# A change to a kernel

A Trainium2 kernel in raw Bass. Each change is traced through the code before it is run; then its result is given, and at the end why.

## The inputs

The reference program's inputs, by name, type and shape:

~~~text
x: float32 [8, 256, 512]
ctx_2048: float32 [8, 256, 512]
L0_attn_Wq: float32 [512, 2048]
L0_attn_Wk: float32 [512, 512]
L0_attn_Wv: float32 [512, 512]
L0_attn_Wo: float32 [2048, 512]
L0_attn_bo: float32 [512]
L0_xattn_ssm_kernel: float32 [32, 512]
L0_xattn_D: float32 [32]
L0_ffn_w_gate_up: float32 [4096, 512]
L0_ffn_w_proj: float32 [512, 2048]
~~~

## The kernel

This version passes the check below. Parts that the changes do not touch are left out, as marked.

~~~python
import itertools
from contextlib import ExitStack
import concourse.bass as bass
import numpy as np
from concourse import mybir
F32 = mybir.dt.float32
F16 = mybir.dt.float16
BF16 = mybir.dt.bfloat16
I32 = mybir.dt.int32
U16 = mybir.dt.uint16
ALU = mybir.AluOpType
ACT = mybir.ActivationFunctionType
# ... lines 13 to 16 left out
B, S, D = 8, 256, 512
# ... lines 18 to 24 left out
UNITS = K_UNITS + NG
LATE = 3
EARLY = UNITS - LATE
# ... lines 28 to 68 left out
def decoder_layer(nc, x, ctx_pairs, wq, wk, wv, wo, bo, kern, dcoef, w_gu, w_p, rope_cos, rope_sin, key_bias, query_bias,
# ... lines 70 to 84 left out
    with ExitStack() as stack:
# ... lines 86 to 90 left out
        bank = stack.enter_context(nc.psum_tensor("bank", [P, 8, 512], F32))
# ... lines 92 to 154 left out
                guT = sb2a("guT", [P, DB, 2 * HID], BF16)
                pT = sb2a("pT", [P, HB, D], BF16)
                out_planes = sb2a("out_planes", [P, TT, 2, LB, P], U16)
                token_planes = sb2a("token_planes", [P, TT, 2, D], U16)
                out_rows = sb2a("out_rows", [P, TT, D])
            with ExitStack() as p3:
                sb3 = sb_in(p3)
                outT16 = outT[:].bitcast(U16)
                stage = hbuf[:, TT:, :].rearrange("p a d -> p (a d)").rearrange("p (l s) -> p l s", l=LB)
                hid = sb3("hid", [P, 2, HB, S])
                hn_hi = sb3("hn_hi", [P, HB, S], F16)
                silu = sb3("silu", [P, 2, 2 * S])
                odd_halves = sb3("odd_halves", [P, 2 * DB, S], F16)
                token_halves = sb3("token_halves", [P, TT, 2, D], F16)
                sqsum = sb3("sqsum", [P, 2, 2 * S])
                sumT = sb3("sumT", [P, S])
                mean = sb3("mean", [P, S // SQ])
                rms = sb3("rms", [P, S // SQ])
                rmsT = sb3("rmsT", [P, S])
                ones = sb3("ones", [P, P])
                square = toep[:, 0:2, :]
                pairs = cpair[:].rearrange("p a c n -> p (a c n)").bitcast(F16)
                even_hi, even_lo = [pairs[:, v * DB * S:(v + 1) * DB * S].rearrange("p (k s) -> p k s", k=DB) for v in range(2)]
                even_halves = pairs[:, 0:2 * DB * S].rearrange("p (k s) -> p k s", k=2 * DB)
                h3_halves = (even_halves, odd_halves)
                h3_hi, h3_lo = (even_hi, odd_halves[:, 0:DB]), (even_lo, odd_halves[:, DB:])
                tail_hi, tail_lo = [guT[:, k, :].bitcast(F16).rearrange("p (c s) -> p c s", c=HB) for k in range(2)]
                hn_lo = kv[:].rearrange("p a c n -> p (a c n)").bitcast(F16)[:, 0:HB * S].rearrange("p (c s) -> p c s", c=HB)
        hT_hi, hT_lo = hT_halves[:, 0:DB], hT_halves[:, DB:]
        row_halves = parts[:, RING - 1].rearrange("p a h s -> p (a h s)").bitcast(F16).rearrange("p (i v d) -> p i v d", i=TT, v=2)
        wq_raw = region_o[:].rearrange("p (c k n) -> p c k n", c=Q_PIECES, k=DB)
        wo_parts = region_o[:].bitcast(F16).rearrange("p (c v r n) -> p c v r n", v=2, c=O_PIECES, n=D)
        wo_hi = [wo_parts[:, c, 0] for c in range(O_PIECES)]
        wo_lo = [wo_parts[:, c, 1] for c in range(O_PIECES)]
        wo_slots = region_o[:].rearrange("p (c r n) -> p c r n", c=O_PIECES, n=D)
        wo_raw = ([wo_slots[:, c + O_SHIFT] for c in range(O_PIECES - O_SHIFT)]
                  + [wffn[:, 2 * c + 2:2 * c + 4, :] for c in range(O_SHIFT)])
        wk_raw = region_c[:, 0:DB * KV].rearrange("p (k n) -> p k n", k=DB)
        wv_raw = region_c[:, DB * KV:2 * DB * KV].rearrange("p (k n) -> p k n", k=DB)
        scores_end = 3 * REP * CAUSAL
        sc = region_c[:, 0:scores_end].rearrange("p (n c) -> p n c", n=3)
        rsumT = region_c[:, scores_end + S:]
        sc_first = sc[:, :, 0:REP * S].rearrange("p n (h s) -> p n h s", h=REP)
        sc_second = sc[:, :, REP * S:].rearrange("p n (h s) -> p n h s", h=REP)
        bias_rows = slice(2 * HALF, 2 * HALF + BIAS_ROWS)
        biased = slice(0, 2 * HALF + BIAS_ROWS)
        key_bias_s = xres[:, 0, 0:S // 2].bitcast(F16)
        kpad = ctx_lo[0:HM, CB // 2:].rearrange("p c s -> p (c s)").bitcast(F32)[:, 0:P + D]
        early_squares = ctx_hi[:, CB // 2:].rearrange("p c s -> p (c s)").bitcast(F32).rearrange("p (n c) -> p n c", c=P)
        wo_square, wo_ones = wffn[:, 0, 0:P], wffn[:, 0, P:2 * P]
        wffn_parts = wffn[:].rearrange("p t n -> p (t n)").bitcast(BF16).rearrange("p (v t n) -> p v t n", v=2, t=WQT)
        w_by, w_ternary = wffn_parts[:, 0], wffn_parts[:, 1]
        CUT_SLOT, LAST_IN_CUT = 2, 5
        HALVES = (slice(0, WQT // 2), slice(WQT // 2, WQT))
        cut_from = CUT_SLOT * REP * CAUSAL
        w_cut = region_c[:, cut_from:cut_from + WQT * 512 // 2].bitcast(BF16).rearrange("p (t n) -> p t n", t=WQT)
        def value_half(t, g, v):
# ... lines 212 to 218 stand in the diff
        k_first, k_later = slice(NH * DH, NH * DH + KV // K_UNITS), slice(NH * DH + KV // K_UNITS, NH * DH + KV)
        v_cols = slice(NH * DH + KV, NH * DH + 2 * KV)
        WEIGHTS = {
            I_K: (wk_raw[:, :, first_keys], w_hi[:, :, k_first], w_lo[:, :, k_first]),
            I_V: (wv_raw, w_hi[:, :, v_cols], w_lo[:, :, v_cols]),
            **{n: (wq_raw[:, c], w_hi[:, :, cols], w_lo[:, :, cols]) for c, (n, cols) in enumerate(zip(I_Q, q_cols))},
        }
        BY_ROWS = range(I_K + 1, I_O)
        WO_BY_MAX, WO_BY_ROWS = (0, 1, 3), (6, 7, 2, 4, 5)
        def square_and_ones(n):
            return (early_squares[:, n], early_squares[:, SCALES]) if n != I_O else (wo_square, wo_ones)
        key_bias_in = sem("key_bias_in")
        bo_in = sem("bo_in")
        ident_in = sem("ident_in")
        rope_in = sem("rope_in")
        kern_in = sem("kern_in")
        w_in = [sem(f"w_in{n}") for n in range(2 + Q_PIECES)]
        wo_in = [sem(f"wo_in{n}") for n in range(O_PIECES)]
        xin_in = sem("xin_in")
        xres_in = sem("xres_in")
        wffn_in = sem("wffn_in")
        wpiece_done = sem("wpiece_done")
        wo_row_summed = sem("wo_row_summed")
        wmax_done = sem("wmax_done")
        squared = sem("squared")
        row_summed = sem("row_summed")
        row_squared = sem("row_squared")
        top_filled = sem("top_filled")
        wscale_step = sem("wscale_step")
        w_hi_done = sem("w_hi_done")
        w_lo_done = sem("w_lo_done")
        later_keys_hi_done = sem("later_keys_hi_done")
        later_keys_lo_done = sem("later_keys_lo_done")
        wo_hi_done = sem("wo_hi_done")
        wo_lo_done = sem("wo_lo_done")
        undo_done = sem("undo_done")
        kpad_step = sem("kpad_step")
        kpad_stored = sem("kpad_stored")
        fills = sem("fills")
        ln_step = sem("ln_step")
        var_done = sem("var_done")
        rstd_done = sem("rstd_done")
        ln_done = sem("ln_done")
        t_filled = sem("t_filled")
        hT_hi_done = sem("hT_hi_done")
        hT_lo_done = sem("hT_lo_done")
        hT_in = sem("hT_in")
        v_filled = sem("v_filled")
        unit_filled = sem("unit_filled")
        unit_turned = sem("unit_turned")
        unit_summed = sem("unit_summed")
        unit_hi_done = sem("unit_hi_done")
        unit_lo_done = sem("unit_lo_done")
        unit_stored = [sem(f"unit_stored{n}") for n in range(2)]
        unit_in = [sem(f"unit_in{n}") for n in range(UNITS)]
        v_ready = sem("v_ready")
# ... lines 275 to 289 left out
        wo_filled = sem("wo_filled")
        wo_undone = sem("wo_undone")
        x2_ready = sem("x2_ready")
        x2_mv_done = sem("x2_mv_done")
        x2_stored = sem("x2_stored")
        w_rounded = sem("w_rounded")
        quant_step = sem("quant_step")
        spread_done = sem("spread_done")
        quant_stored = sem("quant_stored")
        x2r_in = [sem(f"x2r_in{n}") for n in range(2)]
        tern_in = sem("tern_in")
        qT_free = sem("qT_free")
        qT_last_free = sem("qT_last_free")
        h2_done = sem("h2_done")
        t2_filled = sem("t2_filled")
        qT_done = sem("qT_done")
        toep_in = [sem(f"toep_in{p}") for p in range(AHEAD)]
        kv_ready = sem("kv_ready")
        y_filled = sem("y_filled")
        y_first_filled = sem("y_first_filled")
        y_free = sem("y_free")
        halved = sem("halved")
        mix_done = sem("mix_done")
        ones_done = sem("ones_done")
        first_staged = sem("first_staged")
        first_mixed = sem("first_mixed")
        staged = sem("staged")
        to_filled = sem("to_filled")
        planes_done = sem("planes_done")
        planes_in = sem("planes_in")
        rows_done = sem("rows_done")
        x3_done = sem("x3_done")
        h3_done = sem("h3_done")
        t3_filled = sem("t3_filled")
        h3_hi_done = sem("h3_hi_done")
        h3_lo_done = sem("h3_lo_done")
        h3_in = sem("h3_in")
        up_filled = sem("up_filled")
        silu_done = sem("silu_done")
        hid_done = sem("hid_done")
        square_done = sem("square_done")
        sqsum_done = sem("sqsum_done")
        sqsum_joined = sem("sqsum_joined")
        sum_filled = sem("sum_filled")
        sum_turned = sem("sum_turned")
        rms_turned = sem("rms_turned")
        mean_done = sem("mean_done")
        rms_done = sem("rms_done")
        hn_done = sem("hn_done")
        hn_hi_done = sem("hn_hi_done")
        hn_lo_done = sem("hn_lo_done")
        down_filled = sem("down_filled")
        y_done = sem("y_done")
        out_stored = sem("out_stored")
        N_ROPE = 2
        FIRST_QUANT_STORES, QUANT_STORES = 16 * (1 + FIRST_PT), 16 * (1 + WQT - GUT)
        FIRST_LOADS, LOADS = 16 * (1 + FIRST_PT // PT_OF_BLOCK), 16 * 2
# ... lines 347 to 353 stand in the diff
        FIRST_OUT, FIRST_TURN3, OUT = 0, 2, 6
        TAIL_SUM_AT, TAIL_BOTH = 5, 3 * HB // 4
        PLACED_K, PLACED_Q = 16 * 3, 16 * 2
        QUANT_STEPS = 11
        THRESHOLDS, DIGITS = 4, 8
        TURN = 512
        GU_TURNS = 2 * HID // TURN
        TURNS = GU_TURNS + HID // TURN
        SC_BANKS, PV_BANKS, SUM_BANK, WO_BANKS = (0, 1, 2), (3, 6), 7, (4, 5)
        def unit_bank(n):
            return SC_BANKS[(n + 2) % 3] if n < EARLY else WO_BANKS[(n - EARLY) % 2]
        FIRST_BANKS = (2, 0, 1, 5, 6, 3, 4, 5, 4, 5)
        AHEAD_BANKS = (4, 5, 4)
        def pv_bank(g):
            return PV_BANKS[g % 2]
        STORES = UNITS // 2
        X2_BANKS, X2_EARLY = SC_BANKS, (B - 1) * TT
        X2_LOADS = (range(0, 6), range(6, X2_EARLY))
        X2_BEHIND_OUTPUT = {3: range(0, 3), 5: range(8, 11), 6: range(11, X2_EARLY)}
        X2_BEHIND_VALUES = {6: range(3, 5), 7: range(5, 8)}
        X2_BEHIND_NORMALISE = {4: range(0, 4), 5: range(4, 7), 6: range(7, 9), 7: range(9, X2_EARLY)}
        def x2_bank(n):
            return X2_BANKS[n % 3] if n < X2_EARLY else (PV_BANKS[1], SUM_BANK)[n - X2_EARLY]
        def turned_x2(n):
            heads = slice(n % TT * (HM // TT), (n % TT + 1) * (HM // TT))
            return (bank[:, x2_bank(n), :].rearrange("p (l h r) -> p l h r", l=LB, r=HD), qT[:, :, n // TT, heads, :])
        LAST_X2 = B * TT - 1
        passed = sem("passed")
        def wait_apart(eng, signal, value):
            eng.wait_ge(signal, value)
            eng.sem_inc(passed, 1)
        block = stack.enter_context(nc.Block())
        @block.sync
        def _(sp):
            def load_x(b):
                sp.dma_start(xin[:], x_t[b]).then_inc(xin_in, 16)
            def load_residual(b):
                sp.dma_start(xres[:], x_t[b]).then_inc(xres_in, 16)
            def load_p_block(block, tiles):
                sp.dma_start(wffn[:, tiles, :].rearrange("p a (c d) -> p (a c) d", d=S), p_t[block]).then_inc(wffn_in, 16)
            def load_first_ffn():
                sp.dma_start(wffn[:, 0:WQT - FIRST_PT, :], gu_tiles[:, 0:WQT - FIRST_PT, :]).then_inc(wffn_in, 16)
                for block in range(FIRST_PT // PT_OF_BLOCK):
                    start = WQT - FIRST_PT + PT_OF_BLOCK * block
                    load_p_block(block, slice(start, start + PT_OF_BLOCK))
            def load_ffn(f):
                sp.dma_start(wffn[:, 0:GUT, :], gu_t[f - 1]).then_inc(wffn_in, 16)
                load_p_block(f + 1, slice(GUT, WQT))
            def store_p_tile(block, half, t):
                sp.dma_start(pq_t[block, :, 2 * half:2 * half + 2, :],
                             w_ternary[:, t, :].rearrange("p (c d) -> p c d", d=S)).then_inc(quant_stored, 16)
            def store_first_ffn():
                sp.wait_ge(quant_step, QUANT_STEPS)
                sp.dma_start(guq_tiles[:, 0:FIRST_GUT, :], w_ternary[:, 0:FIRST_GUT, :]).then_inc(quant_stored, 16)
                for t in range(FIRST_PT):
                    store_p_tile(t // PT_OF_BLOCK, t % PT_OF_BLOCK, WQT - FIRST_PT + t)
            def store_ffn(f):
                sp.wait_ge(quant_step, QUANT_STEPS * (f + 1))
                sp.dma_start(guq_t[f - 1], w_ternary[:, 0:GUT, :]).then_inc(quant_stored, 16)
                for half in range(PT_OF_BLOCK):
                    store_p_tile(f + 1, half, GUT + half)
            def store_x2(b):
                sp.wait_ge(x2_ready, TT * (b + 1))
                sp.dma_start(x2_t[b], xres[:]).then_inc(x2_stored, 16)
            def load_piece(n, dst, src):
                sp.dma_start(dst, src).then_inc(w_in[n], 16)
            sp.dma_start(ident_s[:], ident).then_inc(ident_in, 16)
            load_x(0)
            wq_t = wq.rearrange("(k p) n -> p k n", p=P)
            load_piece(I_K, wk_raw, wk.rearrange("(k p) n -> p k n", p=P))
            load_piece(I_Q[0], wq_raw[:, 0], wq_t[:, :, q_cols[0]])
            sp.dma_start(cos_s[:], rope_cos).then_inc(rope_in, 16)
            sp.dma_start(sin_s[:], rope_sin).then_inc(rope_in, 16)
            sp.dma_start(key_bias_s[bias_rows], key_bias).then_inc(key_bias_in, 16)
            load_piece(I_Q[1], wq_raw[:, 1], wq_t[:, :, q_cols[1]])
            load_piece(I_V, wv_raw, wv.rearrange("(k p) n -> p k n", p=P))
            for c in range(2, Q_PIECES):
                load_piece(I_Q[c], wq_raw[:, c], wq_t[:, :, q_cols[c]])
            sp.dma_start(q_high[bias_rows], query_bias).then_inc(bias_in, 16)
            sp.dma_start(bo_s[:], bo.partition_broadcast(P)).then_inc(bo_in, 16)
            sp.dma_start(kpad[:, P:P + D], kern).then_inc(kern_in, 16)
            sp.dma_start(dcol[:], dcoef.rearrange("(h a) -> h a", a=1)).then_inc(kern_in, 16)
            load_first_ffn()
            sp.wait_ge(t_filled, TT)
            load_x(1)
            def store_unit(b, n):
                sp.wait_ge(unit_lo_done, UNITS * b + n + 1)
                sp.dma_start(halves_d[n].rearrange("c r j s -> (r j) c s"),
                             halves[:, n % 2].rearrange("p v a s -> p (v a) s")).then_inc(unit_stored[n % 2], 16)
            def place(dst, n, heads, components, rows):
                sp.dma_start(dst[rows:rows + len(components) * HALF, heads, :].rearrange("p j s -> p (j s)"),
                             halves_d[n, components.start:components.stop].rearrange("c r j s -> (c r) (j s)")
                             ).then_inc(unit_in[n], 16)
            def place_unit(b, n):
                sp.wait_ge(unit_stored[n % 2], 16 * (STORES * b + n // 2 + 1))
                if n in KEY_UNITS:
                    heads = slice(REP * KEY_UNITS[n], REP * (KEY_UNITS[n] + 1))
                    place(k_high, n, heads, range(0, 2), 0)
                    place(k_high, n, heads, range(0, 2), DH)
                    place(k_low, n, heads, range(2, 4), 0)
                else:
                    heads = slice(REP * QUERY_UNITS[n], REP * (QUERY_UNITS[n] + 1))
                    place(q_both, n, heads, range(0, 4), 0)
                    place(q_high, n, heads, range(0, 2), 0)
            def place_units(b, units):
                for n in units:
                    store_unit(b, n)
                    if n > units[0]:
                        place_unit(b, n - 1)
                place_unit(b, units[-1])
            def place_early(b):
                place_units(b, range(EARLY))
            for n in range(2):
                store_unit(0, n)
# ... lines 468 to 478 stand in the diff
                    else:
                        sp.wait_ge(w_rounded, 1)
                    sp.dma_start(wo_raw[c], wo.rearrange("(k p) n -> p k n", p=P)[:, o_rows[c], :]).then_inc(wo_in[c], 16)
            sp.wait_ge(bias_done, Q_PIECES)
            load_residual(0)
            sp.wait_ge(t_filled, 2 * TT)
            load_x(2)
            place_early(1)
            def load_head(h, p):
                src = bass.AP(kpad_d.tensor, h * (P + D) + 1, [[1, P], [1, D]])
                sp.dma_start(toep[:, p, :], src).then_inc(toep_in[p], 16)
                sp.dma_start(cpair[:, p], ctx_pairs[h]).then_inc(toep_in[p], 16)
            def next_residual(b, seen):
                sp.wait_ge(x2_stored, 16 * b)
                sp.wait_ge(ln_step, seen)
                load_residual(b)
            def late_units(b):
                for n in range(EARLY, UNITS):
                    store_unit(b, n)
                    place_unit(b, n)
            def next_share(f):
                sp.wait_ge(quant_stored, QUANT_STORES * (f - 1) + FIRST_QUANT_STORES)
                load_ffn(f)
            def turn_rows(b):
                for i in range(TT):
                    wait_apart(sp, hT_lo_done, TT * b + i + 1)
                    sp.dma_start_transpose(hT_halves[:, :, i * P:(i + 1) * P],
                                           row_halves[:, i].rearrange("p v d -> p (v d)")).then_inc(hT_in, 16)
            def next_inputs(b):
                turn_rows(b + 1)
                next_share(b)
                next_residual(b, 4 * TT * b + 4 * TT)
                load_x(b + 2)
                place_early(b + 1)
            store_x2(0)
            late_units(1)
            store_first_ffn()
            next_inputs(1)
            with sp.Fori(2, B - 2) as b:
                store_x2(b - 1)
                late_units(b)
                store_ffn(b - 1)
                next_inputs(b)
            store_x2(B - 3)
            late_units(B - 2)
            store_ffn(B - 3)
            turn_rows(B - 1)
            next_share(B - 2)
            next_residual(B - 2, 4 * TT * (B - 1))
            place_early(B - 1)
            store_x2(B - 2)
            place_units(B - 1, range(EARLY, EARLY + 1))
            next_residual(B - 1, 4 * TT * (B - 1) + 2 * TT)
            for n in range(EARLY + 1, UNITS):
                place_units(B - 1, range(n, n + 1))
            def load_x2(n):
# ... lines 535 to 580 left out
        def _(pe):
# ... lines 582 to 596 left out
            def project(b, n, first=False, to=None, between=None):
                if n == 0 and not first and to is None:
                    pe.wait_ge(hT_in, 16 * TT * (b - 1))
                elif n == 0:
                    pe.wait_ge(hT_lo_done, TT * (b + 1))
                elif to is not None and n == 2:
                    pe.wait_ge(unit_turned, UNITS * b + 1)
                elif first and n in (6, 7):
                    pe.wait_ge(v_ready, n - 5)
                elif first and n >= 8:
                    pe.wait_ge(unit_turned, n - 1)
                elif not first and 3 <= n < EARLY:
                    pe.wait_ge(unit_turned, UNITS * b + n - 2)
                elif not first and n >= EARLY + TT:
                    pe.wait_ge(unit_turned, UNITS * b + n - 1)
                elif not first and n >= EARLY:
                    pe.wait_ge(v_ready, TT * b + n - EARLY + 1)
                col = NH * DH + 2 * P * KEY_UNITS[n] if n in KEY_UNITS else 2 * P * QUERY_UNITS[n]
                if to is None:
                    to = FIRST_BANKS[n] if first else unit_bank(n)
                for t in range(2):
                    if t and between is not None:
                        top(between)
                    mm = feature_tile(bank[:, to, t * S:(t + 1) * S], col + t * P)
                mm.then_inc(unit_filled, 1)
# ... lines 622 to 631 left out
            def scores(b, g, first=False):
# ... lines 633 to 637 left out
                else:
                    pe.wait_ge(unit_turned, 3 if first else UNITS * b + EARLY)
# ... lines 640 to 701 left out
            def filler(b, step):
                if step < TT:
                    project_values(b, step, False)
                elif step < TT + LATE:
                    project(b, EARLY + step - TT)
                else:
                    output(b, step - WO_AFTER)
            def attend(b):
                for step in range(STEPS):
# ... lines 711 to 716 left out
                left = range(STEPS - WO_AFTER, NG)
                for n in range(EARLY):
                    project(b + 1, n)
# ... lines 720 to 728 left out
            def last_batch():
                b = B - 1
                for step in range(STEPS):
# ... lines 732 to 734 left out
                    for n in X2_BEHIND_OUTPUT.get(step - WO_AFTER, ()):
# ... lines 736 to 740 left out
                    for n in X2_BEHIND_VALUES.get(step - 2, ()):
                        turn_x2(n)
                for g in range(STEPS - WO_AFTER, NG):
                    output(b, g)
                    for n in X2_BEHIND_OUTPUT.get(g, ()):
                        turn_x2(n)
            def top(n):
                where, part = TOP_AT[n]
                square, ones = square_and_ones(n)
                if n in BY_ROWS:
                    pe.wait_ge(row_squared, n)
                    if n > I_Q[0]:
                        pe.wait_ge(wscale_step, SCALE_STEPS * (n - 1) + 1)
                else:
                    pe.wait_ge(squared, 1 if n == I_K else 2)
                if n == I_O:
                    pe.wait_ge(fills, 4)
                pe.matmul(bank[:, where, part * P:(part + 1) * P], ones, square, start=True, stop=True).then_inc(top_filled, 1)
            def first_batch():
                pe.wait_ge(fills, 3)
                top(I_K)
                pe.wait_ge(ident_in, 16)
                for i in range(TT):
                    turn(0, i)
                top(I_Q[0])
                pe.wait_ge(w_lo_done, I_K + 1)
                project(0, 0, True, between=I_Q[1])
                top(I_V)
                pe.wait_ge(w_lo_done, I_Q[0] + 1)
                project(0, 1, True)
                project(0, 2, True)
                pe.wait_ge(w_lo_done, I_Q[1] + 1)
                project(0, 3, True)
                top(I_Q[2])
                project(0, 4, True)
                pe.wait_ge(later_keys_lo_done, 1)
                project(0, 5, True)
                pe.wait_ge(w_lo_done, I_V + 1)
                project_values(0, 0, True)
                scores(0, 0, True)
                top(I_Q[3])
                project_values(0, 1, True)
                scores(0, 1, True)
                pe.wait_ge(w_lo_done, I_Q[2] + 1)
                for n in range(6, 8):
                    project(0, n, True)
                for step in range(2, STEPS):
                    if step == 3:
                        pe.wait_ge(w_lo_done, I_Q[3] + 1)
                    if 3 <= step < 5:
                        project(0, step + 5, True)
                    if 6 <= step < 6 + len(AHEAD_BANKS):
                        project(1, step - 6, to=AHEAD_BANKS[step - 6])
                    if step < NG:
                        scores(0, step, True)
                    if step == 5:
                        pe.wait_ge(unit_turned, UNITS)
                        for i in range(TT):
# ... lines 799 to 809 stand in the diff
                        pe.wait_ge(wo_lo_done, g + 1)
                        output(0, g)
            first_batch()
            for b in range(1, B - 1):
                attend(b)
            last_batch()
            def convolve_some(n, batches, rows):
                p = n % 2
                for l in rows:
                    dst = bank[:, 4 * p + l, :].rearrange("p (b c) -> p b c", c=HD * HD)[:, batches, 0:NP]
                    for m in range(l + 1):
                        d = l - m
                        mm = pe.matmul(dst, toep[:, n, d * P:(d + 1) * P], kv[:, p, m * B + batches.start:m * B + batches.stop, :],
                                       start=(m == 0), stop=(m == l))
                return mm
            def convolve(h, n):
                pe.wait_ge(kv_ready, h + 1)
                convolve_some(n, slice(0, B), range(LB)).then_inc(y_filled, 1)
            pe.wait_ge(qT_free, X2_EARLY)
            pe.wait_ge(pv_free, NG * B)
            convolve(0, 0)
            pe.wait_ge(kv_ready, 2)
            pe.wait_ge(wo_undone, TT * B)
            convolve_some(1, slice(0, B), (0, 1))
            for n in range(X2_EARLY, B * TT):
                turn_x2(n)
            pe.wait_ge(qT_free, LAST_X2)
            convolve_some(1, slice(0, B), (2,))
            pe.wait_ge(qT_last_free, 1)
            convolve_some(1, slice(0, B), (3,)).then_inc(y_filled, 1)
            for h in range(2, AHEAD):
                pe.wait_ge(y_free, h - 1)
                convolve(h, h)
            with pe.Fori(1, HM // AHEAD - 1) as q:
                for n in range(AHEAD):
                    pe.wait_ge(y_free, AHEAD * q + n - 1)
                    convolve(AHEAD * q + n, n)
            for n in range(AHEAD - 1):
                pe.wait_ge(y_free, HM - AHEAD + n - 1)
                convolve(HM - AHEAD + n, n)
            def turn_out_tile(i, to):
                for k in range(LB):
                    mm = pe.transpose(bank[:, to + i, k * P:(k + 1) * P], stage[:, k, i * P:(i + 1) * P], ident_s[:])
                mm.then_inc(to_filled, 1)
            def turn_out(b):
                pe.wait_ge(staged, b + 1)
                for i in range(TT):
                    turn_out_tile(i, OUT)
            def turn_h3_tile(b, i, to):
                pe.wait_ge(h3_done, TT * b + i + 1)
                for k in range(DB):
                    mm = pe.transpose(bank[:, to + i, k * P:(k + 1) * P], hbuf[:, i, k * P:(k + 1) * P], ident_s[:])
                mm.then_inc(t3_filled, 1)
            def turn_h3(b):
                for i in range(TT):
                    turn_h3_tile(b, i, OUT)
            def first_up():
# ... lines 867 to 955 left out
        def _(act):
# ... lines 957 to 976 left out
            def high_wo(c):
                if c == 0:
                    act.wait_ge(wscale_step, SCALE_STEPS * (I_O + 1))
# ... lines 980 to 982 left out
                act.activation(wo_hi[c], wo_raw[c], ACT.Copy, scale=wscale[:, I_O:I_O + 1]).then_inc(wo_hi_done, 1)
# ... lines 984 to 1008 left out
            def attend(b):
                for step in range(STEPS):
# ... lines 1011 to 1022 left out
                    if 2 <= step < 2 + LATE:
                        high_unit(b, EARLY + step - 2)
# ... lines 1025 to 1028 left out
                for n in range(EARLY):
# ... lines 1030 to 1039 left out
            def last_batch():
                b = B - 1
                for step in range(STEPS):
# ... lines 1043 to 1050 left out
                    for n in X2_BEHIND_OUTPUT.get(step - WO_AFTER, ()):
                        take_x2(n)
                    if 2 <= step < 2 + LATE:
                        high_unit(b, EARLY + step - 2)
                    for n in X2_BEHIND_VALUES.get(step - 2, ()):
                        take_x2(n)
                high_ctx(b, NG - 1, False)
                for g in range(STEPS - WO_AFTER, NG):
                    for n in X2_BEHIND_OUTPUT.get(g, ()):
# ... lines 1060 to 1068 left out
            def first_batch():
# ... lines 1070 to 1098 left out
                for step in range(2, STEPS):
# ... lines 1100 to 1108 left out
                    for c in {7: (6,), 8: (7, 2), 9: (4, 5)}.get(step, ()):
# ... lines 1110 to 1112 left out
                    if 7 <= step < 7 + len(AHEAD_BANKS):
# ... lines 1114 to 1117 left out
                for n in range(len(AHEAD_BANKS), EARLY):
# ... lines 1119 to 1121 left out
                    if n == EARLY - 2:
                        for tiles in HALVES:
                            spread(0, gthr, w_cut, THRESHOLDS, tiles)
                    if n == EARLY - 1:
# ... lines 1126 to 1213 left out
        def _(dve):
# ... lines 1215 to 1278 left out
            def find_scale(n):
                one = slice(n, n + 1)
                where, part = TOP_AT[n]
# ... lines 1282 to 1285 left out
                floor = 2.0 ** -50 if n in (I_V, I_O) else W_FLOOR
# ... lines 1287 to 1321 left out
            def largest_of_wo(c):
                n = WO_BY_MAX.index(c)
                dve.wait_ge(wo_in[c], 16)
                dve.tensor_reduce(wmax_piece[:, n:n + 1], wo_raw[c], AX_XY, ALU.max, apply_absolute_value=True
                                  ).then_inc(wpiece_done, 1)
            def largest_row_of_wo():
                dve.wait_ge(wo_row_summed, len(WO_BY_ROWS) + 1)
                dve.tensor_reduce(wmax[:, I_O:I_O + 1], wmax_row[:], AX_X, ALU.max).then_inc(wmax_done, 1)
                square(I_O)
            def low_wo(c):
                dve.wait_ge(wo_hi_done, c + 1)
                dve.scalar_tensor_tensor(wo_lo[c], wo_raw[c], wscale[:, I_O:I_O + 1], wo_hi[c], ALU.mult, ALU.subtract
# ... lines 1334 to 1369 left out
            def low_unit(b, n):
                dve.wait_ge(unit_hi_done, UNITS * b + n + 1)
                dve.tensor_tensor(halves[:, n % 2, 1], parts[:, n % RING, 0], halves[:, n % 2, 0], ALU.subtract
                                  ).then_inc(unit_lo_done, 1)
            def attend(b):
                for step in range(STEPS):
                    if step == 0:
                        find_below(b - 1)
                    if 2 <= step < 2 + LATE:
                        rotate(b, EARLY + step - 2)
# ... lines 1380 to 1383 left out
                    if 2 <= step < 2 + LATE:
                        low_unit(b, EARLY + step - 2)
# ... lines 1386 to 1398 left out
                for n in range(EARLY):
# ... lines 1400 to 1404 left out
                    if n:
                        low_unit(b + 1, n - 1)
# ... lines 1407 to 1409 left out
                low_unit(b + 1, EARLY - 1)
# ... lines 1411 to 1413 left out
                for part, tiles in enumerate(X2_LOADS):
                    if n == tiles.start:
                        dve.wait_ge(x2r_in[part], 16)
                if n == X2_EARLY:
                    dve.wait_ge(rstd_done, B + 2)
                if n >= 2 * TT:
                    dve.wait_ge(t2_filled, n - 2 * TT + 1)
                dve.tensor_scalar(hbuf[:, n % (2 * TT), :], x2r[:, n, :], ln2_mv[:, n, 0:1], ln2_rstd[:, n:n + 1],
                                  ALU.subtract, ALU.mult).then_inc(h2_done, 1)
            def last_batch():
                b = B - 1
                for step in range(STEPS):
                    if step == 0:
                        find_below(b - 1)
                    if step == 1:
                        scale_digits(b - 1, 0)
                    if 2 <= step < 2 + LATE:
                        rotate(b, EARLY + step - 2)
                    if step >= 2:
                        normalise(b, step - 2, False)
                    if 2 <= step < 2 + LATE:
                        low_unit(b, EARLY + step - 2)
                    if step == 2:
                        for i in range(TT):
                            statistics_of_x2(i, 2 * TT * b)
                    if 4 <= step < 6:
                        scale_digits(b - 1, step - 3)
                    for n in X2_BEHIND_NORMALISE.get(step - 2, ()):
                        standardise_x2(n)
                for i in range(TT):
                    output(b, i, x2r[:, X2_EARLY + i, :])
                for i in range(TT):
                    dve.wait_ge(x2_ready, TT * b + i + 1)
                    n = X2_EARLY + i
                    statistics(x2r[:, n, :], i, (2 * B - 1) * TT + i, ln2_mv[:, n, :])
                for n in range(X2_EARLY, B * TT):
                    standardise_x2(n)
            def first_batch():
                prepare(0, 0)
                dve.wait_ge(ident_in, 16)
                largest(I_K)
                prepared(0)
                find_scale(I_K)
                find_scale(I_Q[0])
                low_weight(I_K)
                for i in range(TT):
                    low(0, i)
                low_weight(I_Q[0])
                find_scale(I_Q[1])
                lay_bias(0)
                dve.wait_ge(rope_in, 16 * N_ROPE)
                rotate(0, 0, True)
                find_scale(I_V)
                low_weight(I_Q[1])
                rotate(0, 1, True)
                low_unit(0, 0)
                rotate(0, 2, True)
# ... lines 1471 to 1483 stand in the diff
                dve.memset(kpad[:, 0:P], 0.0).then_inc(kpad_step, 1)
                dve.wait_ge(kern_in, 32)
                dve.tensor_tensor(kpad[:, P:P + 1], kpad[:, P:P + 1], dcol[:], ALU.add).then_inc(kpad_step, 1)
                low_weight(I_Q[3])
                low_unit(0, 5)
                rotate(0, 6, True)
                rotate(0, 7, True)
                low_unit(0, 6)
                for step in range(2, STEPS):
                    if 3 <= step < 5:
                        rotate(0, step + 5, True)
                    if step == 2:
                        prepare(1, TT)
                    if step == 5:
                        for i in range(TT):
# ... lines 1499 to 1504 stand in the diff
                    if step < Q_PIECES:
# ... lines 1506 to 1516 stand in the diff
                                  1.0 / (ACT_SCALE * W_TOP * W_TOP * V_DOWN), ALU.mult, ALU.mult).then_inc(undo_done, 1)
                for n in range(len(AHEAD_BANKS), EARLY):
                    rotate(1, n)
                    for c in range(2 * n - 3 if n > len(AHEAD_BANKS) else 0, 2 * n - 1):
                        if c < O_PIECES:
                            low_wo(c)
                        if c == O_PIECES - 3:
                            find_thresholds(0)
                    if n > len(AHEAD_BANKS):
                        low_unit(1, n - 1)
                    if n == EARLY - 1:
                        dve.wait_ge(bo_in, 16)
                        for i in range(TT):
                            output(0, i)
                low_unit(1, EARLY - 1)
                find_above(0)
            first_batch()
            with dve.Fori(1, B - 1) as b:
                attend(b)
            last_batch()
            dve.wait_ge(t2_filled, LAST_X2 + 1)
            src, dst = turned_x2(LAST_X2)
            dve.tensor_copy(dst[:, :, :, 0:HD], src)
            dve.tensor_copy(dst[:, :, :, HD:WRAP], src[:, :, :, 0:WRAP - HD]).then_inc(qT_last_free, 1)
            dve.wait_ge(qT_free, LAST_X2)
            dve.wait_ge(qT_last_free, 1)
            dve.sem_inc(mix_done, 1)
            def mix(h, p, first=False):
                dve.wait_ge(y_filled, h + 1)
                mix_behind(h, p, slice(0, LB * B))
                if not first:
                    dve.wait_ge(mix_done, h)
                mix_ahead(h, p, slice(0, LB * B)).then_inc(y_free, 1)
            def views(h, p, b):
                y = bank[:, 4 * p:4 * p + 4, :].rearrange("p l (b x) -> p (l b) x", b=B)
                q = qT[:, :, :, bass.ds(h, 1), :].rearrange("p l b a r -> p (l b) (a r)")
                return y[:, b], q[:, b], prod[:, p, b]
            def windows(v, offset, by):
                return bass.AP(v.tensor, v.offset + offset, [*v.ap[0:-1], *by])
            def mix_behind(h, p, b):
                y, q, slots = views(h, p, b)
                behind = ND * HD
                same = windows(q, 0, [[0, ND - 1], [1, HD]])
                dve.tensor_tensor(windows(slots, behind + 1, [[HD + 1, ND - 1], [1, HD]]), windows(y, HD, [[HD, ND - 1], [1, HD]]),
                                  same, ALU.mult)
                opposite = windows(y, ND * HD, [[1, ND]])
                dve.tensor_tensor(windows(slots, behind, [[HD + 1, ND]]), opposite, windows(q, ND, [[1, ND]]), ALU.mult)
                dve.tensor_tensor(windows(slots, HD * HD - ND, [[1, ND]]), opposite, windows(q, 0, [[1, ND]]), ALU.mult)
            def mix_ahead(h, p, b):
                y, q, slots = views(h, p, b)
                ahead = [[HD, ND], [1, HD]]
                return dve.tensor_tensor(windows(slots, 0, ahead), windows(y, 0, ahead), windows(q, 0, [[1, ND], [1, HD]]), ALU.mult)
            def gather(h, p, b=slice(0, LB * B), terms=ND):
                if terms == ND:
                    dve.wait_ge(halved, h + 1)
                slots = views(h, p, b)[2]
# ... lines 1573 to 1703 left out
        def _(pool):
# ... lines 1705 to 1737 left out
            def attend(b):
                for step in range(STEPS):
# ... lines 1740 to 1743 left out
                    if 2 <= step < 2 + LATE:
                        add_parts(b, EARLY + step - 2)
# ... lines 1746 to 1751 left out
                for g in range(STEPS - 3, NG):
                    low_ctx(b, g)
                for n in range(EARLY):
# ... lines 1755 to 1762 left out
            def last_batch():
                b = B - 1
                early, rest = slice(0, X2_EARLY), slice(X2_EARLY, B * TT)
                for step in range(STEPS):
# ... lines 1767 to 1770 left out
                    if 2 <= step < 2 + LATE:
                        add_parts(b, EARLY + step - 2)
# ... lines 1773 to 1779 left out
                for g in range(STEPS - 3, NG):
                    low_ctx(b, g)
                for n in range(NG + 4 - STEPS):
# ... lines 1783 to 1785 left out
            def first_batch():
# ... lines 1787 to 1799 left out
                for step in range(2, STEPS):
# ... lines 1801 to 1815 left out
                    if 6 <= step < 6 + len(AHEAD_BANKS):
# ... lines 1817 to 1819 left out
                for n in range(len(AHEAD_BANKS), EARLY):
# ... lines 1821 to 1917 left out
~~~

## The check

Each version is built for the chip and then run in the instruction-level simulator with its race detector on. The run must end, and the outputs must be finite and agree with the reference within bounds. A version can fail by a data race, a semaphore race, a deadlock, NaN or inf, wrong values, a read of memory that it has not written, or a refusal by the build. The simulator fills memory that was never written with NaN and refuses most reads of bytes that still belong to an earlier tile.

## Change 1, to the kernel above

~~~diff
--- before.py
+++ after.py
@@ -212,7 +212,7 @@
             return v_s[:, t, g * DH + v * SQ:g * DH + (v + 1) * SQ]
         I_K, I_V, I_O = 0, 3, 6
         I_Q = (1, 2, 4, 5)
-        TOP_AT = ((7, 0), (6, 0), (7, 2), (7, 3), (7, 0), (7, 1), (1, 0))
+        TOP_AT = ((7, 0), (6, 0), (7, 2), (7, 3), (7, 0), (7, 1), (7, 2))
         q_cols = [slice(c * (NH * DH // Q_PIECES), (c + 1) * (NH * DH // Q_PIECES)) for c in range(Q_PIECES)]
         o_rows = [slice(c * (CB // O_PIECES), (c + 1) * (CB // O_PIECES)) for c in range(O_PIECES)]
         first_keys, later_keys = slice(0, KV // K_UNITS), slice(KV // K_UNITS, KV)
@@ -347,7 +347,7 @@
         STEPS = NG + 2
         WO_AFTER = 5
         WO_SEEN = 4
-        WO_BEHIND_UNIT = {2: (0,), 8: (1, 6), 9: (7, 2, 4, 5, 3)}
+        WO_BEHIND_UNIT = {7: (0,), 8: (1, 6), 9: (7, 2, 4, 5, 3)}
         OUT_AT = HB // 2 - 3
         ROWS_AT = (3, 4)
         FIRST_OUT_AT, FIRST_TURN3_AT = 3, 6
@@ -468,11 +468,16 @@
             for n in range(2):
                 place_unit(0, n)
             for n in range(2, UNITS):
-                if n == 8:
+                if n == 7:
                     sp.wait_ge(kpad_step, 2)
                     sp.dma_start(kpad_d, kpad).then_inc(kpad_stored, 16)
-                store_unit(0, n)
+                if n < 6:
+                    store_unit(0, n)
+                if 5 <= n < 8:
+                    store_unit(0, n + 1)
                 place_unit(0, n)
+                if n == 8:
+                    store_unit(0, n + 1)
                 for c in WO_BEHIND_UNIT.get(n, ()):
                     if c < O_PIECES - O_SHIFT:
                         sp.wait_ge(w_lo_done, I_Q[(c + O_SHIFT) // 2] + 1)
@@ -799,11 +804,13 @@
                             turn(1, i, WO_BANKS[0])
                     values(0, step - 2, True)
                 pe.wait_ge(tanh_done, NG)
-                project(1, len(AHEAD_BANKS))
-                top(I_O)
-                for n in range(len(AHEAD_BANKS) + 1, EARLY + 1):
-                    if n < EARLY:
-                        project(1, n)
+                for n in range(len(AHEAD_BANKS), 2 * len(AHEAD_BANKS)):
+                    if n == 2 * len(AHEAD_BANKS) - 1:
+                        top(I_O)
+                    project(1, n)
+                for n in range(4, EARLY + 1):
+                    if 2 * len(AHEAD_BANKS) <= n + 2 < EARLY:
+                        project(1, n + 2)
                     if n == 4:
                         pe.wait_ge(unit_turned, UNITS + len(AHEAD_BANKS))
                     for g in range(2 * (n - 4), 2 * (n - 3)):
@@ -1471,13 +1478,13 @@
                 low_unit(0, 1)
                 low_later_keys()
                 low_weight(I_V)
+                low_unit(0, 2)
                 find_scale(I_Q[2])
                 rotate(0, 3, True)
-                low_unit(0, 2)
                 rotate(0, 4, True)
                 low_weight(I_Q[2])
+                low_unit(0, 3)
                 find_scale(I_Q[3])
-                low_unit(0, 3)
                 lay_bias(1)
                 rotate(0, 5, True)
                 low_unit(0, 4)
@@ -1499,6 +1506,8 @@
                             low(1, i, WO_BANKS[0])
                     if 6 <= step < 6 + len(AHEAD_BANKS):
                         rotate(1, step - 6, to=AHEAD_BANKS[step - 6])
+                    if step == STEPS - 1:
+                        largest_of_wo(3)
                     normalise(0, step - 2, True)
                     if step < 5:
                         low_unit(0, step + 5)
@@ -1506,11 +1515,12 @@
                         lay_bias(step)
                     if step == 3:
                         prepared(1)
-                    for c in {5: (0,), 7: (1,), 9: (3,)}.get(step, ()):
+                    for c in {5: (0,), 7: (1,)}.get(step, ()):
                         largest_of_wo(c)
-                    if 7 <= step < 7 + len(AHEAD_BANKS):
+                    if 7 <= step < STEPS - 1:
                         low_unit(1, step - 7)
                 largest_row_of_wo()
+                low_unit(1, STEPS - 8)
                 find_scale(I_O)
                 dve.wait_ge(wscale_step, SCALE_STEPS * I_O + 3)
                 dve.tensor_scalar(undo_o[:], wpow[:, I_V:I_V + 1], wpow[:, I_O:I_O + 1],
~~~

### Trace

1. Hunks in order.
 - `TOP_AT[6]` moves the `I_O` product from bank 1 columns 0:128 to bank 7 columns 256:384.
 - `WO_BEHIND_UNIT` moves the load of output piece 0 from unit 2 to unit 7.
 - The sync queue's unit loop stores one unit ahead from n = 5, and waits for `kpad_step` at n = 7 instead of 8.
 - PE runs `project(1, 3)`, `project(1, 4)`, `top(I_O)`, `project(1, 5)`, then `project(1, 6)` in the output loop.
 - DVE runs `low_unit(0, 2)` before `find_scale(I_Q[2])` and `low_unit(0, 3)` before `find_scale(I_Q[3])`.
 - DVE runs `largest_of_wo(3)` before the last `normalise`, and `low_unit(1, 2)` after `largest_row_of_wo()`.

2. Constants. `FIRST_BANKS` has ten entries and projections run 0..9, so UNITS = 10, EARLY = 7, and STORES = 5. `SC_BANKS`, the eight groups and `STEPS = NG + 2` give NG = 8 and STEPS = 10. Step loops run 2..9.

3. Is every unit stored once? For n = 2, 3, 4 the loop stores n. At n = 5 it stores 5 then 6. At n = 6 it stores 7, at n = 7 it stores 8, and at n = 8 it stores 9 after placing 8. With units 0 and 1 before the loop, the set is 0..9 with no repeat, in rising order.

4. Can two stores in flight meet one wait? `unit_stored[n % 2]` is split by parity. Store 6 (even) follows `place_unit(0, 4)`, which waited for 48, covering 0, 2 and 4. Store 7 follows place 5, which waited for 48 on the odd semaphore. Store 8 follows place 6 (64), and store 9 follows place 7 (64). Each semaphore has one store outstanding, so a full count has a single meaning. `halves_d[n]` is distinct per unit.

5. Does storing ahead close a cycle? Store 6 waits `unit_lo_done` 7. `low_unit(0, 6)` stands after `rotate(0, 7)` and needs `project(0, 7)`, which PE issues after `scores(0, 1)`; that group needs keys of unit 0 and queries of unit 2, both placed before n = 3. Unit 5 holds the later keys, for groups 4 and up, so delaying its placement does not hold these.

6. Store 7 waits for `low_unit(0, 7)` at DVE step 2, behind `normalise(0, 0)`. That needs PE step 2, with `scores(0, 2)` on unit 3, placed. Store 8 waits for step 3, where PE needs unit 4, placed. Store 9 waits for step 4: `normalise(0, 2)` follows `scores(0, 4)`, which needs units 5 and 6, placed at n = 5 and 6. Placing 8 precedes that wait. The high-part writer of unit 8 would need slot 0 free of unit 6, which n = 5 stores. The graph runs forward only.

7. The `kpad_step` wait at n = 7: value 2 comes from the DVE add on `kpad`, before `low_unit(0, 5)`. The kern loads were issued long before the loop. Store 7 at n = 6 already implies DVE is past that point, so the wait is nearly free.

8. Output piece 0 at n = 7. Its wait on `w_lo_done` stays, and the count was reached long before. `largest_of_wo(0)` at DVE step 5 waits `wo_in[0]`; the load needs only `unit_lo_done` 9, from step 3. Piece 1 follows store 9 (step 4) and is read at step 7. Piece 3 is queued last at n = 9 and is read at step 9. Piece 6 waits `w_rounded` as before, now behind store 9, which does not need any output piece. Nothing waits on itself.

9. Are all projections of batch 1 issued? `range(3, 6)` gives 3, 4, and at 5 first `top(I_O)`. In `range(4, 8)` the test `6 <= n + 2 < 7` holds only for n = 4, giving `project(1, 6)`. Units 3, 4, 5, 6 once each.

10. Their banks: `unit_bank` gives 2, 0, 1, 2. Units 3, 4 and 5 come after `pe.wait_ge(tanh_done, NG)`, which frees the score banks. `project(1, 5)` waits `unit_turned` 13. `project(1, 6)` reuses bank 2 and waits 14, which is unit (1, 3) turned. DVE's `rotate(1, 3)` follows `find_scale(I_O)`, whose product PE has already issued, and needs no output of batch 0. No cycle.

11. Would `project(1, 5)` have overwritten the product? In bank 1 it would, before `find_scale(I_O)` had read it. The product now sits in bank 7, so this is the reason for the move. The later `output(0, g)` calls use banks 4 and 5, guarded by `unit_turned` 13.

12. Does bank 7 still hold batch 0's row sums, or is it being read, when `top(I_O)` writes with `start=True`? The flag clears the bits of the whole bank, so an open group matters; a live reader matters too, since two engines may not be in one bank and quadrant without an order. PE has issued `values(0, 7)` earlier in its queue, so no group is open. The sum's reader is `normalise(0, 7)` or something it awaits. `top(I_O)` waits `squared` 2, which `square(I_O)` raises inside `largest_row_of_wo()`, placed after `normalise(0, 7)` on DVE. The Trainium skill's PSUM page calls the VectorE queue strict FIFO and says engine-attached updates fire on completion. The bank is quiet. `normalise`'s body is left out.

13. The next writer of bank 7 is batch 1's sum in `attend(1)`. PE reaches it only after all `wo_lo_done` waits, and `low_wo` needs `wscale` from `find_scale(I_O)`, so its read of columns 256:384 is over. Operands are the same 128-column shape, legal in one bank.

14. `largest_of_wo(3)` earlier: the index in `WO_BY_MAX` stays 2 and the order 0, 1, 3 holds. `low_unit(1, 2)`: step 7 and 8 do units 0 and 1, then `STEPS - 8` = 2, before `low_unit(1, 3)`. The count order of `unit_lo_done` is kept. `largest_row_of_wo()` now precedes it; the row sums have no visible need of unit (1, 2)'s low part, although ScalarE and Pool lines there are left out.

15. The first-batch DVE moves. `low_unit(0, 2)` waits `unit_hi_done` 3; `rotate(0, 2)` stands before it and slot 0 is stored by the sync queue after `low_unit(0, 0)`. Could ScalarE hold `high_unit(0, 2)` behind a rounding that needs `find_scale(I_Q[2])`? That would be a deadlock. The same question stands for unit 3 and `find_scale(I_Q[3])`; `rotate(0, 3)` and slot 1's store of unit 1 precede that one. ScalarE's order is in lines left out, so this cannot be closed either way. The printed lines show no cycle: PE's `top(I_Q[2])` needs only `wscale_step` of the earlier scale.

16. Weighing. Every count and bank in print closes. The riskiest access is `top(I_O)` writing into bank 7, closed by `pe.wait_ge(squared, 1 if n == I_K else 2)` with `square(I_O)` behind the last `normalise`. The remaining doubt is a deadlock through ScalarE's unprinted order in step 15. The forecast is a pass.

Verdict before the run: it passes the check (chance of passing: 77 in 100).

### Result

The version passed the check. It also gave the right result on a Trainium2 chip.

## Why change 1 passed

A near version failed with a data race:

~~~text
PsumBankConflict: PSUM bank conflict (core 0): DVE READ(bank) and the earlier PE WRITE(bank) both use PSUM bank 1, partitions 0-31, and nothing orders them: the earlier instruction is PE instruction #794 and engine DVE is only synchronized with PE instructions through #791.
Prior Instruction I-1633 :  PE Matmult out=[dt.float32@bank_set+512:[[4096, 128], [1, 256]]] in=[dt.float16@hT_halves_set:[[2048, 128], [1, 256]], dt.float16@w_lo_set+2304:[[12288, 128], [1, 128]]] start_tensor_calc=False stop_tensor_calc=False tile_size=(128, 128) tile_position=(0, 0) 
[cut]
~~~

From that version to this one:

~~~diff
--- before.py
+++ after.py
@@ -213,5 +213,5 @@
         I_K, I_V, I_O = 0, 3, 6
         I_Q = (1, 2, 4, 5)
-        TOP_AT = ((7, 0), (6, 0), (7, 2), (7, 3), (7, 0), (7, 1), (1, 0))
+        TOP_AT = ((7, 0), (6, 0), (7, 2), (7, 3), (7, 0), (7, 1), (7, 2))
         q_cols = [slice(c * (NH * DH // Q_PIECES), (c + 1) * (NH * DH // Q_PIECES)) for c in range(Q_PIECES)]
         o_rows = [slice(c * (CB // O_PIECES), (c + 1) * (CB // O_PIECES)) for c in range(O_PIECES)]
~~~

PE now issues `top(I_O)` and then `project(1, 5)` back to back. `unit_bank(5)` is `SC_BANKS[1]`, bank 1. That projection's only printed wait is `unit_turned` 13, which `rotate(1, 2)` meets before DVE runs `find_scale(I_O)`. Nothing orders it after that read.

With `TOP_AT[6]` at `(1, 0)`, the near version had DVE reading bank 1 while PE filled it. The message names a DVE read of `bank`, likely in `find_scale`. It also names PE #794, a 256-column fp16 matmul at `bank_set+512` reading `w_lo`, likely part of `project(1, 5)`.

The kernel before the change also used bank 1. There `project(1, 5)` came after outputs guarded by `pe.wait_ge(wo_lo_done, g + 1)`, and `low_wo` follows `find_scale(I_O)` on DVE.

Here `(7, 2)` puts the product in `SUM_BANK`. Its write waits `squared` 2, raised by `square(I_O)` behind the last `normalise(0, 7)`. The next batch's sum comes only after the `wo_lo_done` waits.

The checker's message gives the rule: one bank and quadrant, two engines, no order. The PSUM page agrees, and there it is a real hardware collision.

The trace in hindsight. The forecast was right. Steps 11 to 13 decided it: `project(1, 5)` would have hit the product in bank 1, bank 7 is quiet when written, and the read ends before its next writer. The near version's run bears out step 11.

One clause of step 15 is too narrow: `top(I_Q[2])` does not need only `wscale_step`, since the printed code also has `pe.wait_ge(row_squared, n)` there.

Step 5 (which units hold which keys), step 6 (what `scores(0, 4)` needs), step 8 (the `w_lo_done` count), step 12 (the reader of the sums) and step 14 (ScalarE and Pool) rested partly on left-out lines. Step 15 left ScalarE's order open. The pass settles that no deadlock arises there, and the chip run also ended with the right result.

To carry over. When a projection is moved ahead of outputs whose waits stood between it and a scratch PSUM product, compare its bank with the product's bank and find the wait that orders it after the product's reader; if none is left, the two need different banks or an added wait that gives that order.
